# A change to a kernel

A Trainium2 kernel in raw Bass. Each change is traced through the code before it is run; then its result is given, and at the end why.

## The inputs

The reference program's inputs, by name, type and shape:

~~~text
L0_attn_x: float32 [1, 2048, 512]
L0_attn_ln1_g: float32 [512]
L0_attn_ln1_b: float32 [512]
L0_attn_ln2_g: float32 [512]
L0_attn_ln2_b: float32 [512]
L0_attn_tm_g: float32 [512]
L0_attn_tm_b: float32 [512]
L0_attn_time_decay: float32 [512]
L0_attn_time_first: float32 [512]
L0_attn_Wk: float32 [512, 512]
L0_attn_Wv: float32 [512, 512]
L0_attn_Wr: float32 [512, 512]
L0_attn_Wo: float32 [512, 512]
L0_attn_bo: float32 [512]
L0_attn_cm_g: float32 [512]
L0_attn_cm_b: float32 [512]
L0_attn_Wck: float32 [512, 2048]
L0_attn_Wcv: float32 [2048, 512]
L0_attn_Wcr: float32 [512, 512]
L0_ffn_gate_w: float32 [512, 32]
L0_ffn_e_bias: float32 [32]
L0_ffn_Wu: float32 [32, 512, 256]
L0_ffn_Wd: float32 [32, 256, 512]
L0_ffn_Wsu: float32 [512, 1024]
L0_ffn_Wsd: float32 [1024, 512]
~~~

## The kernel

This version passes the check below. Parts that the changes do not touch are left out, as marked.

~~~python
import concourse.bass as bass
from concourse import mybir
from contextlib import ExitStack
F = mybir.dt.float32
R = mybir.dt.float32r
HALF = mybir.dt.float16
I32 = mybir.dt.int32
U32 = mybir.dt.uint32
ALU = mybir.AluOpType
ACT = mybir.ActivationFunctionType
AX = mybir.AxisListType.X
P = 128
T, H = 2048, 512
NT = T // P
BT = 4
NB = NT // BT
BLK = BT * P
C = H // P
# ... lines 19 to 22 left out
E, EI, TOPK, GROUPS = 32, 256, 4, 4
# ... lines 24 to 35 left out
    def __init__(self, engine, sem, base=0):
        self.engine, self.sem, self.base, self.k = engine, sem, base, 0
# ... lines 38 to 46 left out
def program(nc, a, out, scratch):
    ctx = ExitStack()
    sem_names = {}
    def sem(name):
        if name not in sem_names:
            sem_names[name] = ctx.enter_context(nc.semaphore(name))
        return sem_names[name]
    def at(name, shape, dt, kb):
        return nc.alloc_sbuf_tensor_at(name, shape, dt, offset=SBUF0 + int(kb * KB))
    with ctx:
# ... lines 57 to 59 left out
        hT_d = scratch("hT_d", [NB, P, 2, C, BLK])
# ... lines 61 to 64 left out
        open_rows = shx_d[T - BLK:T].rearrange("(n p) (u d) -> p n u d", p=P, u=2)
        spare_rows = [m[T:T + 2 * P].rearrange("(n p) (u d) -> p n u d", p=P, u=2) for m in (res_d, shx_d)]
        ident = at("ident", [P, P], F, 200.5)
        onesq = at("onesq", [P, P], F, 201)
# ... lines 69 to 79 left out
        wck = [[at(f"wck_{s}{q}", [P, C, BLK], R, 32 * n + 8 * q) for q in range(4)] for n, s in enumerate(("hi", "lo"))]
# ... lines 81 to 86 left out
        pv = at("pv", [P, C, H], F, 16)
        tmp0 = at("tmp0", [P, BT, H], F, 24)
# ... lines 89 to 92 left out
        xs = at("xs", [P, C, BLK + 1], F, 186)
        mix = [[at(f"mix_{s}{n}", [P, C, BLK], R, kb) for s, kb in zip(("hi", "lo"), kbs)]
# ... lines 95 to 98 left out
        mx = [at(f"mx{n}", [P, C, BLK], F, kb) for n, kb in enumerate((144, 172.5))]
        raws = {name: at(f"raw_{name}", [P, C, H], F, kb) for name, kb in (
            ("wr", 164.5), ("wcr", 72), ("wcv0", 88), ("wcv1", 88), ("wcv2", 172.5), ("wcv3", 172.5),
            ("wck0", 32), ("wck1", 40), ("wck2", 48), ("wck3", 56))}
        vmb = at("vmb", [P, C, P], F, 160.5)
# ... lines 104 to 106 left out
        tm_g, tm_b, decay, tf_g, om_g, tf_b, dsum, dwb, vm = (at(name, [P, C], F, 184.5 + n / 32) for n, name in enumerate(
            ("tm_g", "tm_b", "decay", "tf_g", "om_g", "tf_b", "dsum", "dwb", "vm")))
# ... lines 109 to 115 left out
        f2 = at("f2", [P, BT, H], F, 120)
        hb = at("hb", [P, BT, H], F, 128)
        xcT = [at(f"xcT_{s}", [P, C, BLK + 1], R, 136 + 8.0625 * n) for n, s in enumerate(("hi", "lo"))]
        rc = at("rc", [P, BT, H], F, 152.5)
        ra = at("ra", [P, 2, BLK], F, 160.5)
        ksp = [at(f"ksp_{s}", [P, 2, BLK], R, 164.5 + 4 * n) for n, s in enumerate(("hi", "lo"))]
        hT = [at(f"hT_{c}", [P, 2, BLK], R, kb) for c, kb in enumerate((172.5, 176.5, 196, 186))]
        gw = [at(f"gw_{s}", [P, C, E], R, 180.5 + 0.5 * n) for n, s in enumerate(("hi", "lo"))]
        gwf = at("gwf", [P, C, E], F, 181.5)
        sgT = at("sgT", [E, BLK], F, 182)
# ... lines 126 to 128 left out
        hT3 = at("hT3", [P, 2, C, BLK], R, 96)
        wsd = [at(f"wsd_{s}", [P, NSI, H], R, 32 + 16 * n) for n, s in enumerate(("hi", "lo"))]
        hTb = at("hTb", [P, 2, 2, C, BLK], R, 64)
# ... lines 132 to 141 left out
        before = at("before", [P, GROUPS, GROUPS], F, 181.5)
# ... lines 143 to 169 left out
        bank = [ctx.enter_context(nc.psum_tensor(f"bank{i}", [P, 512], F)) for i in range(8)]
        block = ctx.enter_context(nc.Block())
        RSQRT_STEPS = 2 + 9
        def rsqrt_of(dve, st, v, y, half, magic, t):
            st.do(nc.vector.tensor_scalar(half, v.bitcast(I32), 1, None, ALU.logical_shift_right))
            st.sync()
            st.do(nc.vector.tensor_scalar(magic, half, -1.0, float(0x5F3759DF), ALU.mult, ALU.add))
            guess = magic.bitcast(F)
            for _ in range(3):
                st.sync()
                st.do(nc.vector.scalar_tensor_tensor(out=t, in0=guess, scalar=-0.5, in1=guess, op0=ALU.mult, op1=ALU.mult))
                st.sync()
                st.do(nc.vector.tensor_tensor(t, t, v, ALU.mult))
                st.sync()
                st.do(nc.vector.scalar_tensor_tensor(out=y, in0=t, scalar=1.5, in1=guess, op0=ALU.add, op1=ALU.mult))
# ... lines 185 to 189 left out
        def stats(dve, st, src, eps):
            for j in range(BT):
                st.do(nc.vector.bn_stats(bns[:, j], src[:, j]))
            st.sync(apart=True)
            for j in range(BT):
                st.do(nc.vector.bn_aggr(bna[:, j], bns[:, j]))
            st.sync()
            st.do(nc.vector.tensor_scalar(nsc[:, 1], bna[:, :, 1], eps, None, ALU.add))
            st.sync()
        SETS = ((0, 1), (2, 3, 4, 5), (6, 7, 8, 9), (10, 11, 12, 13), (14, 15))
# ... lines 200 to 205 stand in the diff
                  **{f"wcv{q}": wcv[q // 2] for q in range(4)}}
        SPLIT_ORDER = ("wr", "wcv0", "wck0", "wcr", "wcv1", "wcv2", "wck1", "wck2", "wck3", "wcv3")
        def split_count(name):
            return SPLIT_ORDER.index(name) + 1
        def raw_loaded(name):
            return ("wcv_raw", 16 * int(name[3]) + 16) if name.startswith("wcv") else (f"{name}_raw", 16)
        def act_hi(act, name):
            hi, lo = SPLITS[name]
            loaded, count = raw_loaded(name)
            act.wait_ge(sem(loaded), count)
            nc.scalar.activation(flat(hi), flat(raws[name]), ACT.Copy).then_inc(sem("whi"), 1)
        def dve_lo(dve, name):
            hi, lo = SPLITS[name]
            dve.wait_ge(sem("whi"), split_count(name))
            nc.vector.tensor_tensor(flat(lo), flat(raws[name]), flat(hi), ALU.subtract).then_inc(sem("wlo"), 1)
        def dve_params(dve, st):
            dve.wait_ge(sem("pt_in"), 16 * 4)
            st.do(nc.vector.tensor_tensor(tf_g[:], tf[:], tm_g[:], ALU.mult))
            st.do(nc.vector.tensor_tensor(tf_b[:], tf[:], tm_b[:], ALU.mult))
            st.sync()
# ... lines 226 to 232 stand in the diff
            n, m = len(cur), len(prev)
            v, y, t = (chain_f[:, k, 0:2 * n + m] for k in range(3))
            for k, tile in enumerate(prev):
                st.do(nc.vector.bn_stats(bns1[:, k], xt(tile)))
            for k, tile in enumerate(cur):
                if tile % 2 == 0:
                    dve.wait_ge(sem(f"part_in{tile // 2}"), 16)
                st.do(nc.vector.bn_stats(bns0[:, k], xt(tile)))
# ... lines 241 to 246 left out
            if cur:
                st.do(nc.vector.tensor_scalar(v[:, 0:n], bna0[:, 0:n, 1], EPS_OUT, None, ALU.add))
                st.do(nc.vector.tensor_scalar(v[:, n:2 * n], bna0[:, 0:n, 1], 1.0 + EPS_IN, EPS_OUT * EPS_IN,
                                              ALU.mult, ALU.add))
            if prev:
                st.do(nc.vector.tensor_scalar(v[:, 2 * n:], bna1[:, 0:m, 1], EPS_IN, None, ALU.add))
            st.sync()
            rsqrt_of(dve, st, v, y, chain_i[:, 0, 0:2 * n + m], chain_i[:, 1, 0:2 * n + m], t)
            if prev:
                first = prev[0]
                nc.vector.tensor_copy(r2[:, first:first + m], y[:, 2 * n:]).then_inc(sem("norm_in"), 1)
                nc.vector.scalar_tensor_tensor(out=nm2[:, first:first + m], in0=bna1[:, 0:m, 0], scalar=-1.0,
                                               in1=y[:, 2 * n:], op0=ALU.mult, op1=ALU.mult).then_inc(sem("norm_in"), 1)
            if middle:
                middle()
            if cur:
# ... lines 263 to 265 left out
                for k, tile in enumerate(cur):
                    st.do(nc.vector.scalar_tensor_tensor(out=xt(tile), in0=xt(tile), scalar=bna0[:, k, 0:1],
                                                         in1=g1b[:, 0], op0=ALU.subtract, op1=ALU.mult))
                st.do(nc.vector.tensor_copy(mean0[:, first:first + n], bna0[:, 0:n, 0]))
                st.do(nc.vector.tensor_copy(rstd0[:, first:first + n], y[:, 0:n]))
                st.sync()
                for k, tile in enumerate(cur):
                    st.do(nc.vector.scalar_tensor_tensor(out=xt(tile), in0=xt(tile), scalar=y[:, n + k:n + k + 1],
                                                         in1=g1b[:, 1], op0=ALU.mult, op1=ALU.add))
                st.sync()
        def dve_mix(dve, b):
            if b >= 2:
# ... lines 278 to 284 stand in the diff
                dve.wait_ge(sem("mix_in"), b * C + C)
                nc.vector.tensor_copy(xs[:, :, 0:1], xs[:, :, BLK:BLK + 1]).then_inc(sem("xs_free"), 1)
        def pool_mix_lo(pool, b):
            hi, lo = mix[b % 2]
            for c in range(C):
                pool.wait_ge(sem("mixhi_in"), b * C + c + 1)
                nc.gpsimd.tensor_tensor(lo[:, c], mx[b % 2][:, c], hi[:, c], ALU.subtract).then_inc(sem("mixlo_in"), 1)
        def stage1_vector(dve):
            st = Steps(dve, sem("s1_dve"))
            for g in range(4):
                dve_set(dve, st, g)
# ... lines 296 to 305 stand in the diff
            dve.wait_ge(sem("wv_in"), 16)
            for c in range(C):
                nc.vector.scalar_tensor_tensor(out=pv[:, c], in0=bank[c][:], scalar=tm_g[:, c:c + 1], in1=wv[:, c],
# ... lines 309 to 319 stand in the diff
            dve.wait_ge(sem("bob_in"), 16)
            nc.vector.tensor_tensor(sbc[:], bank[1][:], bob[:], ALU.add).then_inc(sem("sbc_in"), 1)
            dve.wait_ge(sem("sbc_in"), 1)
            return front
        def act_decay(act, t):
            if t >= 8:
                act.wait_ge(sem("m_done"), t - 7)
            nc.scalar.activation(dec[:, t % 8], tdb[:], ACT.Exp, scale=ages[:, t:t + 1]).then_inc(sem("dec_in"), 1)
        def act_norm(act, g):
            act.wait_ge(sem("norm_in"), 2 * g + 2)
            for t in SETS[g]:
                nc.scalar.activation(xt(t), xt(t), ACT.Identity, bias=nm2[:, t:t + 1],
                                     scale=r2[:, t:t + 1]).then_inc(sem("n1_in"), 1)
# ... lines 333 to 339 stand in the diff
            act.wait_ge(sem("mix_in"), b * C + c + 1)
            nc.scalar.activation(hi[:, c], mx[b % 2][:, c], ACT.Copy).then_inc(sem("mixhi_in"), 1)
        def act_turned(act, b):
            for c in range(C):
                act_shifted(act, b, c)
                if c:
                    act_mix_hi(act, b, c - 1)
            act_mix_hi(act, b, C - 1)
        def act_gate(act, b, j):
            t = b * BT + j
            act.wait_ge(sem("z_in"), t + 1)
            if b == 0:
                act.wait_ge(sem("pv_in"), C)
            if t >= BT + 2:
                act.wait_ge(sem(f"zo_st{t % 2}"), 16 * (t // 2) - 16 * BT // 2)
            nc.scalar.activation(f2[:, j] if b == 0 else zo[t % 2][:], bank[6 + t % 2][:],
                                 ACT.Sigmoid).then_inc(sem("z_free"), 1)
        def stage1_scalar(act):
# ... lines 358 to 367 left out
            for c in range(C):
                nc.scalar.activation(unused[:], ages_row[:], ACT.Exp, scale=decay[:, c:c + 1],
                                     accum_out=dsum[:, c:c + 1]).then_inc(sem("dsum_in"), 1)
                act.wait_ge(sem("dsum_in"), c + 1)
# ... lines 372 to 375 left out
            act_hi(act, "wcv0")
            for t in range(12, NT):
                act_decay(act, t)
            act_norm(act, 3)
            act_turned(act, 0)
            act_norm(act, 4)
            act_hi(act, "wck0")
            act_turned(act, 1)
# ... lines 384 to 412 stand in the diff
                           allow_small_or_imprecise_dtypes=True).then_inc(sem("ages_in"), 1)
            nc.gpsimd.iota(ages_row[:], [[1, T]], base=0, channel_multiplier=0,
                           allow_small_or_imprecise_dtypes=True).then_inc(sem("ages_in"), 1)
            nc.gpsimd.memset(ident[:], 0.0).then_inc(sem("cst"), 1)
            nc.gpsimd.memset(onesq[:], 1.0).then_inc(sem("cst"), 1)
            nc.gpsimd.memset(zrow[:], 0.0).then_inc(sem("cst"), 1)
            pool.wait_ge(sem("cst"), 3)
            nc.gpsimd.affine_select(out=ident[:], in_=ident[:], compare_op=ALU.not_equal, fill=1.0, base=0,
                                    pattern=[[-1, P]], channel_multiplier=1).then_inc(sem("cst"), 1)
            nc.gpsimd.affine_select(out=tri[:], in_=onesq[:], compare_op=ALU.is_gt, fill=0.0, base=0,
                                    pattern=[[1, P]], channel_multiplier=-1).then_inc(sem("cst"), 1)
            for b in range(NB):
                pool_mix_lo(pool, b)
        def pe_decayed(pe, *tiles):
            for t in tiles:
                pe.wait_ge(sem("n1_in"), t + 1)
                pe.wait_ge(sem("dec_in"), t + 1)
                for c in range(C):
                    i = nc.tensor.matmul(bank[c][:], xt(t)[:, c * P:(c + 1) * P], dec[:, t % 8], start=t == 0,
                                         stop=t == NT - 1)
# ... lines 433 to 442 stand in the diff
            hilo = mix[b % 2]
            for j in tiles:
                t = b * BT + j
# ... lines 446 to 451 stand in the diff
            pe.wait_ge(sem("wv_in"), 16)
            pe.wait_ge(sem("pt_in"), 16 * 4)
            for h in range(C):
                for c in range(C):
                    i = nc.tensor.matmul(bank[7][:, h:h + 1], wv[:, c, h * P:(h + 1) * P], tm_b[:, c:c + 1],
                                         start=c == 0, stop=c == C - 1)
            i.then_inc(sem("wb_in"), 1)
        def pe_vmix(pe):
# ... lines 460 to 468 stand in the diff
            for h in range(C):
                i = nc.tensor.matmul(bank[1][:], vmb[:, h], wo[:, h], start=h == 0, stop=h == C - 1)
            i.then_inc(sem("srow_in"), 1)
        def stage1_tensor(pe):
            pe_decayed(pe, 0, 1)
            pe_beta(pe)
            pe_decayed(pe, *range(2, 10))
            pe.wait_ge(sem("cst"), 5)
            pe_turn(pe, 0, 0, 1, 2, 3)
            pe_decayed(pe, *range(10, 14))
            pe_turn(pe, 1, 0, 1, 2, 3)
            pe_decayed(pe, 14, 15)
# ... lines 481 to 499 stand in the diff
                for k, (l, r) in enumerate(parts):
                    i = nc.tensor.matmul(dst, lhs(l, c), rhs(r, c), start=c == 0 and k == 0,
                                         stop=c == n - 1 and k == 2)
            return i
        def vec(name):
            return a[name].partition_broadcast(P)
        x_rows = a["L0_attn_x"][0].rearrange("(b j p) d -> b p j d", j=BT, p=P)
        wck_rows = a["L0_attn_Wck"].rearrange("(c p) (q n) -> q p c n", p=P, q=4)
# ... lines 508 to 511 left out
        def sp_raw(sp, name, rows):
            sp.dma_start(raws[name][:], rows).then_inc(sem(raw_loaded(name)[0]), 16)
        def sp_x(sp, n):
            sp.dma_start((f1_flat if n < 4 else xq[:])[:, 2 * (n % 4):2 * (n % 4) + 2], x_pairs[n]).then_inc(sem(f"part_in{n}"), 16)
        def sp_gate(sp, b, *tiles):
            for j in tiles:
                t = b * BT + j
                sp.wait_ge(sem("z_free"), t + 1)
                sp.dma_start(z_d[t * P:(t + 1) * P], zo[t % 2][:]).then_inc(sem(f"zo_st{t % 2}"), 16)
# ... lines 521 to 528 left out
        def stage1_sync(sp):
# ... lines 530 to 532 left out
            for name, credit in (("u_in", 4), ("h_st", 16), ("kc_free", 2), ("klo_in", 2), ("vc_done", 2),
                                 ("loTH_in", 8), ("ht_st", 16),
# ... lines 535 to 541 left out
            for tile, v in ((tm_g, "tm_g"), (tm_b, "tm_b"), (tf, "time_first"), (decay, "time_decay")):
# ... lines 543 to 554 left out
            sp.dma_start(gwf[:], square("L0_ffn_gate_w")).then_inc(sem("gwf_in"), 16)
            sp.wait_ge(sem("cst"), 5)
            for n in range(2):
                for u in range(2):
                    for rows in spare_rows:
                        sp.dma_start(rows[:, n, u], zrow[:].bitcast(F)).then_inc(sem("spare_st"), 16)
            sp.wait_ge(sem("tr_in"), 2 * C)
            for b in range(2):
                sp.dma_start(f1[:, b], x_rows[b]).then_inc(sem("x2_in"), 16)
            store_wcv(sp, 0)
            sp.wait_ge(sem("wst"), 32)
            sp_raw(sp, "wcv1", wcv_rows[1])
# ... lines 567 to 575 stand in the diff
        TH_AT = 3
        FRONT, TAIL = 4 * BT + 2 * (STATS_STEPS + RSQRT_STEPS) + 3 * BT, STATS_STEPS + RSQRT_STEPS
        def xx(b, j):
            return f1[:, bass.ds(b & 1, 1), j].rearrange("p a d -> p (a d)")
        def dve_front_x(dve, b, x0=tmp):
            st = Steps(dve, sem("front_dve"), b * FRONT - (0 if isinstance(b, int) and b == 0 else BT))
            wait_apart(dve, sem("x2_in"), 32 if isinstance(b, int) else 16 * b + 16)
            if not isinstance(b, int):
                wait_apart(dve, sem("ht_st"), 16 * C * (b - 1) + 16)
                wait_apart(dve, sem("lg_in"), b - 1)
            for j in range(BT):
                st.do(nc.vector.tensor_scalar(x0[:, j], xx(b, j), mean0[:, bass.ds(b * BT + j, 1)],
                                              rstd0[:, bass.ds(b * BT + j, 1)], ALU.subtract, ALU.mult))
            return st
        def dve_front(dve, b, st=None, x0=tmp, before=()):
            if st is None:
                st = dve_front_x(dve, b)
            opening = isinstance(b, int) and b == 0
            if not opening:
                wait_apart(dve, sem("zl_in"), 16 * b)
            for j in range(BT):
                if opening:
                    dve.wait_ge(sem("z_free"), j + 1)
                st.do(nc.vector.tensor_tensor(f2[:, j], f2[:, j], sbc[:], ALU.mult))
            st.sync()
            for j in range(BT):
                st.do(nc.vector.tensor_tensor(f2[:, j], f2[:, j], x0[:, j], ALU.add))
            st.sync()
            if not opening:
                for j in range(BT):
                    st.do(nc.vector.tensor_tensor(xx(b, j), xx(b, j), f2[:, j], ALU.add))
            to = tmp0 if opening else f2
            for n in (0, 2):
                src = f2 if n == 0 else to
# ... lines 610 to 613 left out
                for j in range(BT):
                    st.do(nc.vector.scalar_tensor_tensor(out=to[:, j], in0=src[:, j], scalar=bna[:, j, 0:1],
                                                         in1=g2b[:, n], op0=ALU.subtract, op1=ALU.mult))
                st.sync()
                for j in range(BT):
                    i = nc.vector.scalar_tensor_tensor(out=to[:, j], in0=to[:, j], scalar=nsc[:, 2, j:j + 1],
                                                       in1=g2b[:, n + 1], op0=ALU.mult, op1=ALU.add)
                    st.do(i) if n == 0 else i.then_inc(sem("xc_in"), 1)
                if n == 0:
# ... lines 623 to 632 stand in the diff
            dve.wait_ge(sem("h_st"), 16 * b + 16)
            for j in range(BT):
                nc.vector.tensor_tensor(hb[:, j], rc[:, j], bank[j][:], ALU.mult).then_inc(sem("u_in"), 1)
        def dve_tail_b(dve, b):
            st = Steps(dve, sem("tail_dve"), b * TAIL)
            dve.wait_ge(sem("u_in"), 4 + b * BT + BT)
            for j in range(BT):
                nc.vector.tensor_tensor(xx(b, j), xx(b, j), hb[:, j], ALU.add).then_inc(sem("xp_in"), 1)
            wait_apart(dve, sem("xp_in"), b * BT + BT)
            stats(dve, st, f1[:, bass.ds(b & 1, 1)].rearrange("p a j d -> p (a j) d"), EPS_OUT)
            rsqrt(dve, st, nsc[:, 1], nsc[:, 2])
            for j in range(BT):
                nc.vector.tensor_scalar(hb[:, j], xx(b, j), bna[:, j, 0:1], nsc[:, 2, j:j + 1],
                                        ALU.subtract, ALU.mult).then_inc(sem("h_in"), 1)
            dve.wait_ge(sem("h_in"), b * BT + BT)
            assert st.k == TAIL, (st.k, TAIL)
        def dve_lo_h(dve, b):
            for c in range(C):
                dve.wait_ge(sem("hiTH_in"), b * C + c + 1)
                nc.vector.tensor_tensor(hT[c][:, 1], bank[6 + c % 2][:], hT[c][:, 0],
                                        ALU.subtract).then_inc(sem("loTH_in"), 1)
        def stage2_vector(dve, front):
# ... lines 655 to 665 stand in the diff
                nc.vector.tensor_tensor(xx(0, j), xx(0, j), f2[:, j], ALU.add).then_inc(sem("sum0_in"), 1)
            dve.wait_ge(sem("sum0_in"), BT)
            for name in ("wcv2", "wck1", "wck2", "wck3"):
                dve_lo(dve, name)
            dve_front(dve, 1, before=(lambda: dve_lo(dve, "wcv3"), lambda: None))
            dve.wait_ge(sem("wst"), 32 * 4)
            with dve.Fori(1, NB - 1) as b:
                dve_lo_xc(dve, b)
                dve_tail_a(dve, b - 1)
# ... lines 675 to 677 left out
            dve_lo_xc(dve, NB - 1)
# ... lines 679 to 684 left out
            lo3(dve, nc.vector, ORDER3[3])
            dve_lo_h(dve, NB - 1)
        def act_hi_xc(act, b, first=False):
            act.wait_ge(sem("trT_in"), b * C + 1)
            if first:
                act.wait_ge(sem("carry2"), 2)
            else:
                for s in range(2):
                    nc.scalar.activation(xcT[s][:, :, 0:1], xcT[s][:, :, BLK:BLK + 1], ACT.Copy).then_inc(sem("carry2"), 1)
# ... lines 694 to 700 stand in the diff
                act.wait_ge(sem("rcp_in"), b * BT + j + 1)
                nc.scalar.activation(rc[:, j], bank[6 + j % 2][:], ACT.Sigmoid).then_inc(sem("rc_in"), 1)
        def act_inner(act, n, i, router=None, kc=4):
            act.wait_ge(sem("kc_in"), n + 1)
            act.wait_ge(sem("klo_in"), n + 1)
            nc.scalar.activation(ra[:, i % 2], bank[kc + i % 2][:], ACT.Relu).then_inc(sem("kc_free"), 1)
            act.wait_ge(sem("kc_free"), n + 3)
            nc.scalar.activation(ra[:, i % 2], ra[:, i % 2], ACT.Square).then_inc(sem("sq"), 1)
            if router is not None:
# ... lines 710 to 712 left out
            nc.scalar.activation(ksp[0][:, i % 2], ra[:, i % 2], ACT.Copy).then_inc(sem("khi_in"), 1)
        def act_hi_h(act, b, c):
            act.wait_ge(sem("trH_in"), b * C + c + 1)
            act.wait_ge(sem("ht_st"), 16 * C * b + 16)
            nc.scalar.activation(hT[c][:, 0], bank[6 + c % 2][:], ACT.Copy).then_inc(sem("hiTH_in"), 1)
# ... lines 718 to 722 left out
                act.wait_ge(sem("lg_in"), b + 1)
                nc.scalar.activation(sgT[:], bank[5][0:E], ACT.Sigmoid).then_inc(sem("sg_in"), 1)
        def act_router_behind(act, b, i):
            if i == TH_AT:
                act_hi_h(act, b, 2)
                act_hi_h(act, b, 3)
            if i == TH_AT + 2:
                wait_apart(act, sem("tsc_in"), b + 1)
                nc.scalar.activation(scores[:, bass.ds(b * BT, BT)].rearrange("p j e -> p (j e)"), bank[6][:, 0:BT * E],
# ... lines 732 to 738 stand in the diff
            for i in range(NCI):
                act_inner(act, b * NCI + i, i, None if first else b - 1)
                if first and i in EARLY:
                    act_hi(act, EARLY[i])
# ... lines 743 to 750 stand in the diff
                act_block2(act, b)
            act_block2(act, NB - 1, last=True)
        def pool_inner(pool, n, i):
            pool.wait_ge(sem("khi_in"), n + 1)
            nc.gpsimd.tensor_tensor(ksp[1][:, i % 2], ra[:, i % 2], ksp[0][:, i % 2],
                                    ALU.subtract).then_inc(sem("klo_in"), 1)
        def stage2_gpsimd(pool):
            with pool.Fori(0, NB) as b:
# ... lines 759 to 764 left out
        def pe_inner_down(pe, n, i, last, rhs, to=0):
            pe.wait_ge(sem("klo_in"), n + 3)
            for j in range(BT):
                for k, (l, r) in enumerate(((0, 0), (0, 1), (1, 0))):
                    m = nc.tensor.matmul(bank[to + j][:], ksp[l][:, i % 2, j * P:(j + 1) * P], rhs(r),
                                         start=i == 0 and k == 0, stop=i == last and k == 2)
                if to and i == last:
                    m.then_inc(sem("sum3"), 1)
            if not (to and i == last):
                m.then_inc(sem("vc_done"), 1)
        def pe_logits(pe, b, c):
            pe.wait_ge(sem("loTH_in"), 8 + b * C + c + 1)
            for k, (l, r) in enumerate(((0, 0), (0, 1), (1, 0))):
                m = nc.tensor.matmul(bank[5][0:E], gw[l][:, c], hT[c][:, r], start=c == 0 and k == 0,
# ... lines 779 to 781 left out
        def pe_turn_norm(pe, b, c):
            if c >= 2:
                pe.wait_ge(sem("loTH_in"), 8 + b * C + c - 1)
            for j in range(BT):
                m = nc.tensor.transpose(bank[6 + c % 2][:, j * P:(j + 1) * P], hb[:, j, c * P:(c + 1) * P], ident[:])
# ... lines 787 to 804 left out
                pe_turn_norm(pe, b, 2)
                pe_logits(pe, b, 1)
                pe_turn_norm(pe, b, 3)
            if router and i == TH_AT + 2:
                pe_scores(pe, b)
        def pe_scores(pe, b):
            wait_apart(pe, sem("sg_in"), b + 1)
            for j in range(BT):
# ... lines 813 to 832 stand in the diff
                if i == 0:
                    pe.wait_ge(sem("u_in"), b * BT + 4)
                pe.wait_ge(sem(f"vr_in{i % 4}"), 64 * b + 16 * (i // 4) + 16)
                pe_inner_down(pe, b * NCI + i, i, NCI - 1, lambda s: vring[:, i % 4, s * H:(s + 1) * H])
            def up(i):
                if first and i and i % 4 == 0:
                    pe.wait_ge(sem("wlo"), split_count(f"wck{i // 4}"))
                pe_inner_up(pe, b * NCI + i, i % 4, [m[i // 4] for m in wck], lambda s, c: xcT[s][:, c, 0:BLK])
            for i in range(NCI):
                pe_inner(pe, b - 1, i, b * NCI + i, up, down, not first, b * BT + BT)
            for i in (NCI - 2, NCI - 1):
                if not last:
                    c = 2 * (i - NCI + 2)
                    pe_turn_xc(pe, b + 1, c)
# ... lines 847 to 855 stand in the diff
            with pe.Fori(1, NB - 1) as b:
                pe_block2(pe, b)
            pe_block2(pe, NB - 1, last=True)
        hT_rows = hT_d.rearrange("b p s c t -> b c p s t")
        def sp_tail2(sp, b):
            wait_apart(sp, sem("xp_in"), b * BT + BT)
            sp.dma_start(xp_rows[bass.ds(b, 1)].rearrange("a p j d -> p (a j) d"),
                         f1[:, bass.ds(b & 1, 1)].rearrange("p a j d -> p (a j) d")).then_inc(sem("xp_st"), 16)
            wait_apart(sp, sem("h_in"), b * BT + BT)
            sp.dma_start(h_rows[bass.ds(b, 1)].rearrange("a p j d -> p (a j) d"), hb[:]).then_inc(sem("h_st"), 16)
        def sp_hT(sp, b):
            for c in range(C):
                wait_apart(sp, sem("loTH_in"), 8 + b * C + c + 1)
                sp.dma_start(hT_rows[bass.ds(b, 1), c].rearrange("a p s t -> p (a s) t"),
                             hT[c][:].bitcast(F)).then_inc(sem("ht_st"), 16)
        def sp_block2(sp, b, first=False, last=False):
# ... lines 872 to 878 left out
            if not last:
# ... lines 880 to 882 left out
                sp.dma_start(f2[:], z_rows[bass.ds(b + 1, 1)].rearrange("a p j d -> p (a j) d")).then_inc(sem("zl_in"), 16)
# ... lines 884 to 930 left out
        def pe_counts(pe):
# ... lines 932 to 934 left out
            nc.tensor.matmul(bank[7][:], onesq[:], sel, start=True, stop=True).then_inc(sem("cnt_in"), 1)
# ... lines 936 to 951 left out
        def act_hi3(act, *parts):
            for which, k in parts:
# ... lines 954 to 956 left out
                nc.scalar.activation(dst, src, ACT.Copy).then_inc(sem("w3hi"), 1)
# ... lines 958 to 963 left out
        def act_block3(act, b, router=False):
# ... lines 965 to 974 left out
            for j in range(BT):
                nc.scalar.activation(so[:, j], bank[j][:], ACT.Copy).then_inc(sem("sh_in"), 1)
# ... lines 977 to 993 left out
        def pool_block3(pool, b, first=False, last=False):
# ... lines 995 to 1075 left out
        def routing_vector(dve):
# ... lines 1077 to 1088 left out
            tt(sfc, sc, ebias[:].unsqueeze(1).to_broadcast([P, NT, E]), ALU.add)
# ... lines 1090 to 1101 left out
            tt(gs, hi[:, :, 0].rearrange("p (n g) -> p n g", g=GROUPS), lo[:, :, 0].rearrange("p (n g) -> p n g", g=GROUPS), ALU.add)
# ... lines 1103 to 1109 left out
            tt(eq4, eq4, before[:].unsqueeze(1).to_broadcast(shape4), ALU.mult)
            tt(gt4, gt4, eq4, ALU.add)
            gm = small[:, 1].rearrange("p (n g) -> p n g", g=GROUPS)
            run(v.tensor_reduce(gm, gt4, AX, ALU.add))
            run(v.tensor_scalar(gm, gm, 1.5, None, ALU.is_lt))
            tt(g8, g8, small[:, 1].unsqueeze(2).to_broadcast([P, NT * GROUPS, 8]), ALU.mult)
# ... lines 1116 to 1122 left out
            ones_row = onesq[:, 0:1].to_broadcast([P, NT * E])
            run(v.tensor_tensor_scan(flat(wc), ones_row, flat(wb), 0.0, ALU.mult, ALU.add))
# ... lines 1125 to 1127 left out
            run(v.tensor_reduce(room, wa, AX, ALU.add))
            tt(room, small[:, 3, 0:NT], room, ALU.subtract)
            run(v.tensor_scalar(room, room, float(TOPK), None, ALU.add))
            tt(wc, wc, per_tile(room), ALU.is_le)
            tt(wb, wb, wc, ALU.mult)
            st.do(v.tensor_tensor(sel, wa, wb, ALU.add))
            st.sync()
            v.tensor_scalar(small[:, 4, 0:1], small[:, 3, 0:1], 1.0, None, ALU.mult).then_inc(sem("sel_in"), 1)
            tt(wa, sc, sel, ALU.mult)
            den = small[:, 5, 0:NT]
            run(v.tensor_reduce(den, wa, AX, ALU.add))
            run(v.tensor_scalar(den, den, 1e-20, None, ALU.add))
            run(v.reciprocal(den, den))
            tt(wa, wa, per_tile(den), ALU.mult)
            v.tensor_scalar(share[:], wa, ROUTE_SCALE, None, ALU.mult).then_inc(sem("share_in"), 1)
            run(v.tensor_tensor_scan(flat(wb), ones_row, flat(sel), 0.0, ALU.mult, ALU.add))
            tt(wb, wb, per_tile(four[:]), ALU.subtract)
            tt(wb, wb, sel, ALU.mult)
# ... lines 1146 to 1149 left out
            for n in range(1, NT):
                tt(wc[:, n], wc[:, n - 1], wd[:, n - 1], ALU.add)
            cnt = small[:, 6, 0:E]
            tiles_of = small[:, 6, E:2 * E]
            tt(cnt, wc[:, NT - 1], wd[:, NT - 1], ALU.add)
            run(v.tensor_scalar(cnt, cnt, float(P - 1), None, ALU.add))
# ... lines 1156 to 1160 left out
            run(v.tensor_tensor_scan(ends, onesq[:, 0:E], tiles_of, 0.0, ALU.mult, ALU.add))
            tt(first, ends, tiles_of, ALU.subtract)
            run(v.tensor_scalar(first, first, float(P), None, ALU.mult))
            run(v.tensor_copy(ends_i[:], ends))
            tt(flat(wc), flat(wc), bank[6][:], ALU.add)
            tt(wc, wc, first.unsqueeze(1).to_broadcast([P, NT, E]), ALU.add)
            slot_f = small[:, 0]
            for k in range(TOPK):
                run(v.scalar_tensor_tensor(out=wd, in0=wb, scalar=float(k + 1), in1=wc, op0=ALU.is_equal, op1=ALU.mult))
                run(v.tensor_reduce(slot_f[:, k * NT:(k + 1) * NT], wd, AX, ALU.add))
# ... lines 1171 to 1177 left out
            for k in range(TOPK):
# ... lines 1179 to 1186 left out
                v.tensor_tensor(hot_q[:, k % 2], hot_f[:], token[:].unsqueeze(2).to_broadcast(shape_q),
                                ALU.mult).then_inc(sem("hot_in"), 1)
                dve.wait_ge(sem("hot_in"), k + 1)
            for m in range(SLOT_TILES // E):
# ... lines 1191 to 1193 left out
                run(v.tensor_reduce(small[:, 3 + m // 2, (m % 2) * E:(m % 2) * E + E], cmp4[:], AX, ALU.add))
# ... lines 1195 to 1206 left out
            run(v.tensor_scalar(whole, whole, float(GROUP_MUL), float(-GROUP_MUL), ALU.mult, ALU.add))
# ... lines 1208 to 1213 left out
            run(v.scalar_tensor_tensor(out=row, in0=filled, scalar=0.0, in1=spare[:], op0=ALU.is_equal, op1=ALU.mult))
            run(v.scalar_tensor_tensor(out=row, in0=filled, scalar=-1.0, in1=row, op0=ALU.add, op1=ALU.add))
# ... lines 1216 to 1247 left out
        def down3(pe, i):
            pe_inner_down(pe, N4 + i, i, NSI - 1, lambda s: wsd[s][:, i], to=2)
        def stage4_tensor(pe):
            def tin(i, t, u):
# ... lines 1252 to 1254 left out
                for c in range(C):
                    m = nc.tensor.transpose(bank[u][:, c * P:(c + 1) * P], xg[s][:, c * P:(c + 1) * P], ident[:])
# ... lines 1257 to 1265 left out
            def turn(g, u):
                pe.wait_ge(sem("s4"), g + 1)
                pe.wait_ge(sem("al4"), g + 1)
                for c in range(EI // P):
                    m = nc.tensor.transpose(bank[4 + u][:, c * P:(c + 1) * P], a4[:, u, c * P:(c + 1) * P], ident[:])
# ... lines 1271 to 1313 left out
        def stage4_scalar(act):
            def x_in(g, u):
                act.wait_ge(sem("t4"), g + 1)
                act.wait_ge(sem("u4"), g + 1)
                nc.scalar.activation(xT4[:, u], bank[u][:], ACT.Copy).then_inc(sem("xt4"), 1)
# ... lines 1319 to 1322 left out
            def a_hi(g, u):
                act.wait_ge(sem("at4"), g + 3)
                act.wait_ge(sem("d4"), g + 1)
                nc.scalar.activation(aT4[:, u, 0], bank[4 + u][:, 0:EI], ACT.Copy).then_inc(sem("ah4"), 1)
            def w_hi(g, u, e):
                act.wait_ge(sem("d4"), g + 1)
                wait_apart(act, sem("win"), e + 1)
                nc.scalar.activation(wds[:, u, 0], slot_of(wd8, e), ACT.Copy).then_inc(sem("wh4"), 1)
            def take_y(i, t, u, e, first=False):
# ... lines 1332 to 1335 left out
                nc.scalar.activation(yo[:, t % YRING], bank[6 + u][:], ACT.Copy,
# ... lines 1337 to 1373 left out
        def stage4_vector(dve):
            def square4(g, u):
                dve.wait_ge(sem("r4"), g + 3)
                nc.vector.tensor_tensor(a4[:, u], a4[:, u], a4[:, u], ALU.mult).then_inc(sem("s4"), 1)
# ... lines 1378 to 1417 left out
        def stage4_gpsimd(pool):
            def add_rows(i, k, row):
# ... lines 1420 to 1422 left out
                if not isinstance(g, int) or g > 1:
                    wait_apart(pool, sem(f"y_st{u}"), (g - u) * 8)
                pool.indirect_dma_start(out=(res_d, shx_d)[u], out_offset=bass.IndirectOffsetOnAxis(ap=row.bitcast(U32), axis=0),
                                        in_=yo[:, k % YRING], in_offset=None, compute_op=ALU.add).then_inc(sem(f"y_st{u}"), 16)
# ... lines 1427 to 1478 left out
        part_rows = lambda m: m[0:T - BLK].rearrange("(p n r) d -> p n (r d)", p=P, n=PARTS)
        rest_rows = lambda m: m[T - BLK:T].rearrange("(j p) d -> p j d", p=P)
        def stage5_sync(sp):
            passes = passes_of(sp)
            for u, rows in enumerate((res_d, shx_d)):
                wait_apart(sp, sem(f"y_st{u}"), 8 * GROUP * passes + 8 * GROUP)
                for n in range(PARTS):
                    sp.dma_start(last[u][:, n], part_rows(rows)[:, n]).then_inc(sem(f"part_in{n}"), 16)
                sp.dma_start(rest[u][:], rest_rows(rows)).then_inc(sem(f"part_in{PARTS}"), 16)
# ... lines 1488 to 1494 left out
        def stage5_vector(dve):
            for n in range(PARTS):
                dve.wait_ge(sem(f"part_in{n}"), 16 + 32)
                nc.vector.tensor_tensor(last[0][:, n], last[0][:, n], last[1][:, n], ALU.add).then_inc(sem("o5"), 1)
            dve.wait_ge(sem(f"part_in{PARTS}"), 16 + 32)
            nc.vector.tensor_tensor(rest[0][:], rest[0][:], rest[1][:], ALU.add).then_inc(sem("o5"), 1)
            dve.wait_ge(sem("o5"), PARTS + 1)
            for j in range(BT):
                dve.wait_ge(sem("sum3"), j + 1)
                nc.vector.tensor_tensor(rest[0][:, j], rest[0][:, j], bank[2 + j][:], ALU.add).then_inc(sem("o5"), 1)
# ... lines 1505 to 1559 left out
~~~

## The check

Each version is built for the chip and then run in the instruction-level simulator with its race detector on. The run must end, and the outputs must be finite and agree with the reference within bounds. A version can fail by a data race, a semaphore race, a deadlock, NaN or inf, wrong values, a read of memory that it has not written, or a refusal by the build. The simulator fills memory that was never written with NaN and refuses most reads of bytes that still belong to an earlier tile.

## Change 1, to the kernel above

~~~diff
--- before.py
+++ after.py
@@ -200,6 +200,7 @@
         f1_flat = f1[:].rearrange("p a j d -> p (a j) d")
         def xt(t):
             return f1_flat[:, t] if t < 8 else xq[:, t - 8]
+        TURNED = ((4, 5, 6, 7), (4, 5, 6, 7), (4, 5, 2, 3), (4, 5, 2, 3))
         def flat(m):
             return m[:].rearrange("p c n -> p (c n)")
         SPLITS = {"wr": wr, "wcr": wcr, **{f"wck{q}": [wck[0][q], wck[1][q]] for q in range(4)},
@@ -226,7 +227,10 @@
             st.do(nc.vector.tensor_tensor(om_g[:], tm_g[:], tf_g[:], ALU.subtract))
             st.do(nc.vector.tensor_copy(xs[:, :, 0:1], tf_b[:].unsqueeze(2)))
             st.sync()
-            nc.vector.tensor_copy(dwb[:], tf_b[:]).then_inc(sem("xs_free"), 1)
+            nc.vector.tensor_copy(vm[:], tf_b[:]).then_inc(sem("xs_free"), 1)
+            dve.wait_ge(sem("wb_in"), 1)
+            dve.wait_ge(sem("dsum_in"), C)
+            nc.vector.tensor_tensor(dwb[:], bank[7][:, 0:C], dsum[:], ALU.mult).then_inc(sem("dwb_in"), 1)
         def dve_set(dve, st, g, middle=None):
             cur = SETS[g] if g < len(SETS) else ()
             prev = SETS[g - 1] if g else ()
@@ -278,7 +282,7 @@
                 dve.wait_ge(sem("z_in"), (b - 1) * BT)
             for c in range(C):
                 dve.wait_ge(sem("xs_in"), b * C + c + 1)
-                nc.vector.scalar_tensor_tensor(out=mx[b % 2][:, c], in0=bank[4 + c % 2][:],
+                nc.vector.scalar_tensor_tensor(out=mx[b % 2][:, c], in0=bank[TURNED[b][c]][:],
                                                scalar=tf_g[:, c:c + 1], in1=xs[:, c, 0:BLK],
                                                op0=ALU.mult, op1=ALU.add).then_inc(sem("mix_in"), 1)
             if b + 1 < NB:
@@ -296,10 +300,6 @@
             dve_set(dve, st, 4, middle=lambda: (dve_params(dve, st), dve_mix(dve, 0)))
             dve_set(dve, st, 5)
             dve_lo(dve, "wr")
-            dve.wait_ge(sem("wb_in"), 1)
-            dve.wait_ge(sem("dsum_in"), C)
-            dve.wait_ge(sem("xs_free"), 2)
-            nc.vector.tensor_tensor(dwb[:], bank[7][:, 0:C], dsum[:], ALU.mult).then_inc(sem("dwb_in"), 1)
             dve_mix(dve, 1)
             dve_lo(dve, "wcv0")
             dve.wait_ge(sem("m_done"), NT)
@@ -309,11 +309,10 @@
                                                op0=ALU.mult, op1=ALU.mult).then_inc(sem("pv_in"), 1)
             dve_lo(dve, "wck0")
             dve.wait_ge(sem("dwb_in"), 1)
-            dve.wait_ge(sem("vm_in"), 1)
-            nc.vector.tensor_tensor(vm[:], bank[0][:, 0:C], dwb[:], ALU.add).then_inc(sem("vmc"), 1)
-            dve.wait_ge(sem("vmc"), 1)
             for c in range(C):
-                nc.vector.tensor_scalar(vmb[:, c], onesq[:], vm[:, c:c + 1], None, ALU.mult).then_inc(sem("vmb_in"), 1)
+                dve.wait_ge(sem("vm_in"), c + 1)
+                nc.vector.tensor_scalar(vmb[:, c], bank[0][:, c * P:(c + 1) * P], dwb[:, c:c + 1], None,
+                                        ALU.add).then_inc(sem("vmb_in"), 1)
             front = dve_front_x(dve, 0, tmp0)
             dve_lo(dve, "wcr")
             dve.wait_ge(sem("srow_in"), 1)
@@ -333,7 +332,7 @@
         def act_shifted(act, b, c):
             act.wait_ge(sem("xs_free"), b + 1)
             act.wait_ge(sem("tr_in"), b * C + c + 1)
-            nc.scalar.activation(xs[:, c, 1:BLK + 1], bank[4 + c % 2][:], ACT.Identity, bias=tm_b[:, c:c + 1],
+            nc.scalar.activation(xs[:, c, 1:BLK + 1], bank[TURNED[b][c]][:], ACT.Identity, bias=tm_b[:, c:c + 1],
                                  scale=om_g[:, c:c + 1]).then_inc(sem("xs_in"), 1)
         def act_mix_hi(act, b, c):
             hi, lo = mix[b % 2]
@@ -384,29 +383,33 @@
             act_hi(act, "wcr")
             for j in range(BT):
                 act_gate(act, 0, j)
-            act_shifted(act, 2, 0)
-            act_shifted(act, 2, 1)
+            for c in range(C):
+                act_shifted(act, 2, c)
+            act_mix_hi(act, 2, 0)
+            act_mix_hi(act, 2, 1)
+            act_gate(act, 1, 0)
+            act_mix_hi(act, 2, 2)
+            act_mix_hi(act, 2, 3)
+            act_gate(act, 1, 1)
             act_hi(act, "wcv1")
-            act_mix_hi(act, 2, 0)
-            act_gate(act, 1, 0)
-            act_mix_hi(act, 2, 1)
-            for c in (2, 3):
-                act_shifted(act, 2, c)
-                act_mix_hi(act, 2, c)
-            for j in range(1, BT):
-                act_gate(act, 1, j)
-            act_shifted(act, 3, 0)
-            act_shifted(act, 3, 1)
+            act_gate(act, 1, 2)
+            act_gate(act, 1, 3)
+            for c in range(C):
+                act_shifted(act, 3, c)
             act_gate(act, 2, 0)
-            act_gate(act, 2, 1)
             act_mix_hi(act, 3, 0)
             act_mix_hi(act, 3, 1)
-            for c in (2, 3):
-                act_shifted(act, 3, c)
-                act_mix_hi(act, 3, c)
+            act_gate(act, 2, 1)
+            act_mix_hi(act, 3, 2)
+            act_mix_hi(act, 3, 3)
             for j in (2, 3):
                 act_gate(act, 2, j)
-            for j in range(BT):
+            for j in (0, 1):
+                act_gate(act, 3, j)
+            act.wait_ge(sem("gwf_in"), 16)
+            nc.scalar.activation(gw[0][:], gwf[:], ACT.Copy).then_inc(sem("gwhi"), 1)
+            act_hi_xc(act, 0, first=True)
+            for j in (2, 3):
                 act_gate(act, 3, j)
         def stage1_gpsimd(pool):
             nc.gpsimd.iota(ages[:], [[-P, NT]], base=T - 1, channel_multiplier=-1,
@@ -433,10 +436,14 @@
                 i.then_inc(sem("m_done"), 1)
         def pe_turn(pe, b, *chunks):
             for c in chunks:
-                if b * C + c >= 2:
-                    pe.wait_ge(sem("mix_in"), b * C + c - 1)
+                if TURNED[b][c] != TURNED[b - 1][c]:
+                    pe.wait_ge(sem("pv_in"), C)
+                elif b:
+                    pe.wait_ge(sem("mix_in"), (b - 1) * C + c + 1)
+                elif c == 3:
+                    pe.wait_ge(sem("dwb_in"), 1)
                 for j in range(BT):
-                    i = nc.tensor.transpose(bank[4 + c % 2][:, j * P:(j + 1) * P],
+                    i = nc.tensor.transpose(bank[TURNED[b][c]][:, j * P:(j + 1) * P],
                                             xt(b * BT + j)[:, c * P:(c + 1) * P], ident[:])
                 i.then_inc(sem("tr_in"), 1)
         def pe_gate(pe, b, *tiles):
@@ -446,6 +453,8 @@
                 pe.wait_ge(sem("mixlo_in"), b * C + C)
                 if t >= 2:
                     pe.wait_ge(sem("z_free"), t - 1)
+                else:
+                    pe.wait_ge(sem("mix_in"), C + 3 + t)
                 split_product(bank[6 + t % 2][:], lambda s, c: hilo[s][:, c, j * P:(j + 1) * P],
                               lambda s, c: wr[s][:, c], C).then_inc(sem("z_in"), 1)
         def pe_beta(pe):
@@ -460,9 +469,9 @@
             pe.wait_ge(sem("pv_in"), C)
             for h in range(C):
                 for c in range(C):
-                    i = nc.tensor.matmul(bank[0][:, h:h + 1], pv[:, c, h * P:(h + 1) * P], onesq[:, 0:1],
+                    i = nc.tensor.matmul(bank[0][:, h * P:(h + 1) * P], pv[:, c, h * P:(h + 1) * P], onesq[:],
                                          start=c == 0, stop=c == C - 1)
-            i.then_inc(sem("vm_in"), 1)
+                i.then_inc(sem("vm_in"), 1)
         def pe_row(pe):
             pe.wait_ge(sem("vmb_in"), C)
             pe.wait_ge(sem("wo_in"), 16)
@@ -481,19 +490,18 @@
             pe.wait_ge(sem("wlo"), split_count("wr"))
             pe_gate(pe, 0, 0)
             pe_vmix(pe)
-            pe.wait_ge(sem("dwb_in"), 1)
             pe_gate(pe, 0, 1)
             pe_row(pe)
             pe_gate(pe, 0, 2, 3)
-            pe_turn(pe, 2, 0, 1)
-            pe_gate(pe, 1, 0)
-            pe_turn(pe, 2, 2, 3)
-            pe_gate(pe, 1, 1, 2, 3)
-            pe_turn(pe, 3, 0, 1)
-            pe_gate(pe, 2, 0, 1)
-            pe_turn(pe, 3, 2, 3)
-            pe_gate(pe, 2, 2, 3)
-            pe_gate(pe, 3, 0, 1, 2, 3)
+            pe_turn(pe, 2, 0, 1, 2, 3)
+            pe_gate(pe, 1, 0, 1, 2, 3)
+            pe_turn(pe, 3, 0, 1, 2, 3)
+            pe_gate(pe, 2, 0, 1, 2, 3)
+            pe_gate(pe, 3, 0, 1)
+            pe.wait_ge(sem("mix_in"), NB * C)
+            for c in range(C):
+                pe_turn_xc(pe, 0, c)
+            pe_gate(pe, 3, 2, 3)
         def split_product(dst, lhs, rhs, n):
             parts = [(0, 0), (0, 1), (1, 0)]
             for c in range(n):
@@ -567,9 +575,10 @@
             sp_gate(sp, 1, 0, 1, 2, 3)
             sp_gate(sp, 2, 0, 1, 2, 3)
             sp.wait_ge(sem("tr_in"), NB * C)
+            sp_gate(sp, 3, 0, 1)
             for q in (2, 3):
                 sp_raw(sp, f"wck{q}", wck_rows[q])
-            sp_gate(sp, 3, 0, 1, 2, 3)
+            sp_gate(sp, 3, 2, 3)
             store_wcv(sp, 1)
             sp.wait_ge(sem("z_in"), NT)
             sp_raw(sp, "wcv2", wcv_rows[2])
@@ -623,10 +632,10 @@
                     st.sync()
             dve.wait_ge(sem("xc_in"), b * BT + BT)
             assert st.k == FRONT - (BT if opening else 0), (st.k, FRONT)
-        def dve_lo_xc(dve, b):
+        def dve_lo_xc(dve, b, first=False):
             for c in range(C):
                 dve.wait_ge(sem("hiT_in"), b * C + c + 1)
-                nc.vector.tensor_tensor(xcT[1][:, c, 1:BLK + 1], bank[6 + c % 2][:], xcT[0][:, c, 1:BLK + 1],
+                nc.vector.tensor_tensor(xcT[1][:, c, 1:BLK + 1], bank[TURNED[-1][c] if first else 6 + c % 2][:], xcT[0][:, c, 1:BLK + 1],
                                         ALU.subtract).then_inc(sem("loT_in"), 1)
         def dve_tail_a(dve, b):
             dve.wait_ge(sem("vc_done"), 2 + NCI * (b + 1))
@@ -655,11 +664,11 @@
             dve.wait_ge(sem("par2_in"), 16 * 4)
             dve_front(dve, 0, front, tmp0, before=(
                 lambda: dve_mix(dve, 2), lambda: dve_mix(dve, 3)))
-            dve_lo(dve, "wcv1")
-            dve.wait_ge(sem("z_in"), NB * BT)
+            dve.wait_ge(sem("z_in"), (NB - 1) * BT)
             for s in range(2):
                 nc.vector.memset(xcT[s][:, :, 0:1].bitcast(F), 0.0).then_inc(sem("carry2"), 1)
-            dve_lo_xc(dve, 0)
+            dve_lo(dve, "wcv1")
+            dve_lo_xc(dve, 0, first=True)
             dve.wait_ge(sem("gwhi"), 1)
             nc.vector.tensor_tensor(gw[1][:], gwf[:], gw[0][:], ALU.subtract).then_inc(sem("gwlo"), 1)
             for j in range(BT):
@@ -694,7 +703,7 @@
                 act.wait_ge(sem("carry2"), 2 + 2 * b)
             for c in range(C):
                 act.wait_ge(sem("trT_in"), b * C + c + 1)
-                nc.scalar.activation(xcT[0][:, c, 1:BLK + 1], bank[6 + c % 2][:], ACT.Copy).then_inc(sem("hiT_in"), 1)
+                nc.scalar.activation(xcT[0][:, c, 1:BLK + 1], bank[TURNED[-1][c] if first else 6 + c % 2][:], ACT.Copy).then_inc(sem("hiT_in"), 1)
         def act_rc(act, b):
             act.wait_ge(sem("u_in"), b * BT + 4)
             for j in range(BT):
@@ -732,7 +741,8 @@
                                      ACT.Copy).then_inc(sem("sc_in"), 1)
         EARLY = {0: "wcv2", 1: "wck1", 2: "wck2", 3: "wck3", 5: "wcv3"}
         def act_block2(act, b, first=False, last=False):
-            act_hi_xc(act, b, first)
+            if not first:
+                act_hi_xc(act, b)
             act_rc(act, b)
             if first:
                 gates_stored(act)
@@ -743,8 +753,6 @@
                 if not first:
                     act_router_behind(act, b - 1, i)
         def stage2_scalar(act):
-            act.wait_ge(sem("gwf_in"), 16)
-            nc.scalar.activation(gw[0][:], gwf[:], ACT.Copy).then_inc(sem("gwhi"), 1)
             act_block2(act, 0, first=True)
             act.wait_ge(sem("wst"), 32 * 4)
             with act.Fori(1, NB - 1) as b:
@@ -813,20 +821,25 @@
                 m = nc.tensor.transpose(bank[6][:, j * E:(j + 1) * E], sgT[:, j * P:(j + 1) * P], ident[0:E, 0:E])
             m.then_inc(sem("tsc_in"), 1)
         def pe_turn_xc(pe, b, c):
-            rows = tmp0 if isinstance(b, int) and b == 0 else f2
+            opening = isinstance(b, int) and b == 0
+            rows = tmp0 if opening else f2
+            to = bank[TURNED[-1][c] if opening else 6 + c % 2]
             if c == 0:
                 pe.wait_ge(sem("xc_in"), b * BT + BT)
-                pe.wait_ge(sem("loTH_in"), 4 + b * C)
-            if c >= 2:
+                if not opening:
+                    pe.wait_ge(sem("loTH_in"), 4 + b * C)
+            if c >= 2 and not opening:
                 pe.wait_ge(sem("loT_in"), b * C + c - 1)
             for j in range(BT):
-                m = nc.tensor.transpose(bank[6 + c % 2][:, j * P:(j + 1) * P], rows[:, j, c * P:(c + 1) * P], ident[:])
+                m = nc.tensor.transpose(to[:, j * P:(j + 1) * P], rows[:, j, c * P:(c + 1) * P], ident[:])
             m.then_inc(sem("trT_in"), 1)
         def pe_block2(pe, b, first=False, last=False):
             pe.wait_ge(sem("loT_in"), b * C + C)
             for j in range(BT):
                 if j >= 2:
                     pe.wait_ge(sem("rc_in"), b * BT + j - 1)
+                elif first:
+                    pe.wait_ge(sem("z_free"), NT - 1 + j)
                 split_product(bank[6 + j % 2][:], lambda s, c: xcT[s][:, c, 1 + j * P:1 + (j + 1) * P],
                               lambda s, c: wcr[s][:, c], C).then_inc(sem("rcp_in"), 1)
             def down(i):
@@ -847,9 +860,6 @@
                     pe_turn_xc(pe, b + 1, c + 1)
                 down(i)
         def stage2_tensor(pe):
-            pe.wait_ge(sem("z_free"), NT)
-            for c in range(C):
-                pe_turn_xc(pe, 0, c)
             pe.wait_ge(sem("wlo"), max(split_count("wcr"), split_count("wck0")))
             pe_block2(pe, 0, first=True)
             pe.wait_ge(sem("gwlo"), 1)
~~~

### Trace

1. The hunks in order.
- `TURNED` is added, a table of banks by block and chunk: rows 0 and 1 are (4, 5, 6, 7), rows 2 and 3 are (4, 5, 2, 3).
- `dve_params`: the copy that raises `xs_free` now writes `vm`. The `dwb` product (bank 7 columns 0:4 times `dsum`) moves here behind `wb_in` and `dsum_in`.
- `dve_mix`, `act_shifted`: bank 4 + c % 2 becomes `TURNED[b][c]`.
- `stage1_vector`: the old `dwb` block goes. `vmb` is made from bank 0 and `dwb`, with `vm_in` counted per chunk.
- `stage1_scalar`: reordered; `gw[0]` and `act_hi_xc(act, 0, first=True)` move in.
- `pe_turn`: new waits. `pe_gate`: `mix_in` wait for t < 2. `pe_vmix`: 128-column matmuls. `stage1_tensor`: reordered.
- `stage1_sync`: `sp_gate(sp, 3, ...)` is split.
- `dve_lo_xc`, `act_hi_xc`, `pe_turn_xc`: `TURNED[-1]` banks for the first block. `stage2_vector` waits for `z_in` 12. `act_block2`, `pe_block2` and the stage 2 entries follow.

2. `dve_params` waits for `wb_in` 1 and `dsum_in` 4. It runs as `middle` of `dve_set(dve, st, 4, ...)`. On PE, `pe_beta` comes after `pe_decayed(pe, 0, 1)`, which needs `n1_in` 2 and `dec_in` 2, both reached early. `dsum_in` is raised by four ScalarE activations printed before `act_hi(act, "wcv0")`, `act_norm(act, 3)` and `act_turned(act, 0)`. Can the new wait block the producer of its own value? `act_norm(act, 3)` needs `norm_in` 8. In `dve_set(4)` the `norm_in` increments stand before `middle()`, so they are out already. No cycle is found here.

3. Is `dwb` written before its readers under that name? It is written once, with `dwb_in` raised, and the `vmb` loop follows `dve.wait_ge(sem("dwb_in"), 1)`. `vm` now only takes the copy whose purpose is `xs_free`. `bank[7][:, 0:C]` is written by `pe_beta`, whose last matmul raises `wb_in`. That read is ordered.

4. `pe_turn`, by hand. The condition is `if TURNED[b][c] != TURNED[b - 1][c]`, then `elif b`, then `elif c == 3`. The first call is `pe_turn(pe, 0, 0, 1, 2, 3)`, so b - 1 = -1, and Python takes the last row, (4, 5, 2, 3).
- b=0, c=0: 4 against 4, equal; `b` is 0; c is not 3; no wait.
- b=0, c=1: 5 against 5, equal; no wait.
- b=0, c=2: 6 against 2, unequal; the first branch is taken: `pe.wait_ge(sem("pv_in"), C)`, a wait for 4.
- b=0, c=3: 7 against 3, unequal, the same wait. The `elif c == 3` branch with `dwb_in` is therefore never reached.
- b=1: all equal; waits `mix_in` 1, 2, 3, 4.
- b=2: c=0, 1 wait `mix_in` 5, 6; c=2, 3 wait `pv_in` 4.
- b=3: waits `mix_in` 9 to 12.

5. Can `pv_in` be 4 when PE stands at block 0, chunk 2? The printed increments of `pv_in` are the four `scalar_tensor_tensor` instructions in `stage1_vector`, which follow `dve.wait_ge(sem("m_done"), NT)`, a wait for 16. `m_done` is raised by `pe_decayed` with `i.then_inc(sem("m_done"), 1)`, once per tile. The PE order is `pe_decayed(pe, 0, 1)`, `pe_beta`, `pe_decayed(pe, *range(2, 10))`, `cst` 5, then the turn of block 0. Ten tiles have been issued by then, so `m_done` is at most 10. Tiles 10 to 13 and 14, 15 stand after the turn in PE's own queue.

6. Does anything else break this cycle? PE's matmuls start in program order by the Trainium skill's TensorE page, and a wait in the PE stream holds the later matmuls of that stream. DVE needs tile 15's matmul to pass `m_done` 16, and tile 15 sits behind the wait for `pv_in` 4. A head-start credit on `pv_in` could only be in the left-out part of the `credit` list. The printed uses contradict one: `pe_vmix` and `act_gate` take `pv_in` at C to mean that all four products are done. DVE also stalls earlier: `dve_mix(dve, 0)` needs `xs_in` 3, which needs `tr_in` 3, and `tr_in` stops at 2. The same stall holds `act_turned(act, 0)` on ScalarE. The cycle is complete on every schedule.

7. Remaining places, briefly.
- `pe_vmix`: `bank[0][:, h * P:(h + 1) * P]` fills 4 × 128 = 512 fp32 columns, exactly one 2 KiB bank. Each group starts after the previous one ended, so a clear of the bits in the bank harms no open group. The bank's earlier sums in columns 0:512 are read by the `pv` product before `pv_in` 4.
- `vmb` takes one PSUM input and a `[P, 1]` SBUF scalar on VectorE and writes SBUF, which is legal. It reads bank 0 while PE writes the next h into the same bank: after `vm_in` 1, DVE may read columns 0:128 while PE writes 128:256. The PSUM page gives a same-bank, same-quadrant access by two engines as a collision. That is a second possible fault, reached only after `pv_in` 4.
- `pe_gate` for t = 0, 1 waits `mix_in` 7 and 8, which frees banks 6 and 7 from block 1's chunks 2 and 3.
- `pe_block2`, first: j = 0, 1 wait `z_free` 15 and 16, so the last gates have left banks 6 and 7.

8. Could a race or bad value come before the stall? The work ahead of it includes the decayed sums, the beta product, the high halves of the first splits and the first two turns into banks 4 and 5. Their orders are unchanged, and the new `dwb` product lies behind `dve_mix`'s predecessors with its waits. The `vmb` overlap in step 7 is never reached. The forecast is that PE stops at the third chunk of block 0, waiting for `pv_in` 4, with DVE and ScalarE stopped on `tr_in` 3 behind it: a deadlock on every schedule.

Verdict before the run: it deadlocks (chance of passing: 2 in 100).

### Result

The version deadlocked.

~~~text
DeadlockException: Deadlock detected!
simulate(): machine quiescent with 47 timeline(s) still parked — deadlock:
  core 0 I-1042: parked on SemWait { wait: SyncWait { sync_type: semaphore, id: 182, ant_name: Some("mixhi_in"), wait_mode: sem_ge_imm, wait_value: Some(2), wait_reg: None }, receive_overhead_ns: 35 }
  core 0 I-1848: parked on SemWait { wait: SyncWait { sync_type: semaphore, id: 136, ant_name: Some("tr_in"), wait_mode: sem_ge_imm, wait_value: Some(3), wait_reg: None }, receive_overhead_ns: 8 }
[cut]
~~~

## Trying a fix

Steps 4 to 6 found this: the `tr_in` wait for 3 (I-1848) lacks block 0's third chunk, and the `mixhi_in` wait for 2 (I-1042) lies downstream. The message is cut there. The repair exempts block 0 from `pv_in`; another edit removes step 7's bank 0 overlap.

~~~diff
--- before.py
+++ after.py
@@ -311,5 +311,5 @@
             dve.wait_ge(sem("dwb_in"), 1)
             for c in range(C):
-                dve.wait_ge(sem("vm_in"), c + 1)
+                dve.wait_ge(sem("vm_in"), C)
                 nc.vector.tensor_scalar(vmb[:, c], bank[0][:, c * P:(c + 1) * P], dwb[:, c:c + 1], None,
                                         ALU.add).then_inc(sem("vmb_in"), 1)
@@ -437,5 +437,5 @@
         def pe_turn(pe, b, *chunks):
             for c in chunks:
-                if TURNED[b][c] != TURNED[b - 1][c]:
+                if b and TURNED[b][c] != TURNED[b - 1][c]:
                     pe.wait_ge(sem("pv_in"), C)
                 elif b:
~~~

Block 0 no longer wraps to the last row, so chunk 2 turns freely and chunk 3 waits for `dwb_in` 1, reachable before `dve_mix(dve, 0)`. Block 2 keeps `pv_in` 4. Waiting for `vm_in` 4 adds no cycle, since `pe_vmix` needs no `vmb`. The main risk is a second fault in the reordered first `xc` turns or an address shared with a left-out tile; the printed counts there agree. Chance of passing: 85 in 100.

The patched version passed the check.

The pass confirms that the patched program ends with values in bounds; it was not run on a chip. The `if b and` edit cures the deadlock. The edit to `vm_in` was not tested alone, so its need is not proven by the run. It gives up the change's per-chunk start of `vmb` beside `pe_vmix`. Giving each `h` its own bank among 0 to 3, free after `pv_in` 4, would keep that overlap.

## Why change 1 failed

The deciding rule comes from the code: Python's index -1 names the last row, and a wait in one engine's stream must not stand before the work that its increment depends on. Before the change, `pe_turn` compared no rows. It waited for `mix_in` `b * C + c - 1`, which for block 0's third chunk is 1, a product of a chunk already turned. The changed version would hang on a chip as well, since `pv_in` can never reach 4.

The trace in hindsight. The forecast was right, and by the real cause. Step 4 decided it by running b = 0 through index -1; step 5 closed the cycle. Their counts hold on recount: `mix_in` 1 to 4, 5 and 6, 9 to 12, and `m_done` at most 10.

Step 8 is false in "with DVE and ScalarE stopped on `tr_in` 3": only ScalarE waits there, while DVE waits in `dve_mix` for `xs_in` 3, as step 6 had it.

Step 6 touched the left-out part of the credit list for `pv_in`; the result settles that no such credit saved the run. The bank 0 overlap of step 7 was never reached in the failing run. The patched version lacks it, since bank 0 is read for `vmb` only after `vm_in` 4, so no run shows what the check makes of it.

To carry over. Where a new wait is chosen by comparing a table row with the row at `b - 1`, evaluate it for b = 0, since Python wraps to the last row. Then check that the awaited increment does not depend on work later in the same queue.
